# A change to a kernel

A Trainium2 kernel in raw Bass. Each change is traced through the code before it is run; then its result is given, and at the end why.

## The inputs

From the reference program:

~~~python
kernel_name = 'mk_prb_d2_jaxref_r8_4517a7'
~~~

The reference program's inputs, by name, type and shape:

~~~text
L0_attn_h: float32 [16, 256, 128]
L0_attn_Wqvk: float32 [128, 384]
L0_attn_Wo: float32 [128, 128]
L0_ffn_router_w: float32 [8, 128]
L0_ffn_router_b: float32 [8]
L0_ffn_W: float32 [8, 128, 256]
L0_ffn_V: float32 [8, 128, 256]
L0_ffn_W_out: float32 [8, 256, 128]
L1_attn_Wq: float32 [8, 16, 16]
L1_attn_Wk: float32 [8, 16, 16]
L1_attn_Wv: float32 [8, 16, 16]
L1_attn_W1: float32 [128, 128]
L1_attn_W2: float32 [128, 128]
L1_attn_gn_w: float32 [128]
L1_attn_gn_b: float32 [128]
L1_ffn_Wr: float32 [128, 8]
L1_ffn_br: float32 [8]
L1_ffn_W1: float32 [8, 128, 512]
L1_ffn_b1: float32 [8, 512]
L1_ffn_W2: float32 [8, 512, 128]
L1_ffn_b2: float32 [8, 128]
~~~

## The kernel

This version passes the check below. Parts that the changes do not touch are left out, as marked.

~~~python
from contextlib import ExitStack
import concourse.bass as bass
from concourse import mybir
F32 = mybir.dt.float32
F32R = mybir.dt.float32r
BF16 = mybir.dt.bfloat16
U32 = mybir.dt.uint32
ALU = mybir.AluOpType
ACT = mybir.ActivationFunctionType
AX = mybir.AxisListType
ds = bass.ds
P = 128
B, S, D = 16, 256, 128
N = B * S
NT = N // P
TB = S // P
EPS = 1e-5
H0, HD0 = 16, 8
# ... lines 19 to 26 left out
CLEARS = 8
# ... lines 28 to 31 left out
GH = 4
G0 = B * H0 // GH
G1 = B * H1 // GH
MIDDLE = 39
GPB0 = H0 // GH
RING = 8
# ... lines 38 to 41 left out
FIND = 21
# ... lines 43 to 50 left out
SLOT_ROWS = 64
# ... lines 52 to 61 left out
def build(nc, a, out):
    ctx = ExitStack()
    with ctx:
        def sb(name, shape, dt=F32, where=ctx):
            return where.enter_context(nc.sbuf_tensor(name, shape, dt))
# ... lines 67 to 72 left out
        ident = sb("ident", [P, P])
# ... lines 74 to 79 left out
        before = sb("before", [P, P], BF16)
# ... lines 81 to 98 left out
        era = ExitStack()
        w1_raw = sb("w1_raw", [P, 2 * P + PROJ1], where=era)
        y_top = sb("y_top", [P, NT, D], where=era)
        v_all = sb("v_all", [P, NT, H0 + 1, HD0], where=era)
# ... lines 103 to 132 left out
        y_sb = y_more[:, 0:ST, :]
        act_s = sb("act_s", [P, 2, FH0], where=era)
        act_t = sb("act_t", [P, 2, FH0], where=era)
        act_g = sb("act_g", [P, 2, 2, FH0], where=era)
# ... lines 137 to 143 stand in the diff
        k_st = sb("k_st", [P, PAIRS, GH, S], BF16, where=era)
        qk_p = sb("qk_p", [P, 4, PARTS0, S], BF16, where=era)
        qk_rest = sb("qk_rest", [P, 2, 2, S], where=era)
        with ExitStack() as part:
# ... lines 148 to 150 left out
        with ExitStack() as part:
            stats1 = sb("stats1", [P, NT, 6], where=part)
            o_ring = sb("o_ring", [P, 2, S], where=part)
# ... lines 154 to 158 left out
        era = ExitStack()
# ... lines 160 to 197 left out
        ps = ctx.enter_context(nc.psum_tensor("ps", [P, 8, 512], F32))
        x_in = [sem(f"x_in{c}") for c in range(len(ARRIVE) - 1)]
        w_in, late_in, experts_in = sem("w_in"), sem("late_in"), sem("experts_in")
        zeroed = sem("zeroed")
# ... lines 202 to 218 left out
        early_done, early_max, late_done, late_max = (sem(n) for n in ("early_done", "early_max", "late_done", "late_max"))
        early_left, st_right = sem("early_left"), sem("st_right")
        mtr_done, mneg_done = sem("mtr_done"), sem("mneg_done")
        mrow_in = [sem(f"mrow_in{r}") for r in range(4)]
        early_cut, late_cut = sem("early_cut"), sem("late_cut")
        st_done, exp_done, pv_done, o_evac = sem("st_done"), sem("exp_done"), sem("pv_done"), sem("o_evac")
        o_turned, wv_put, wv_mm = sem("o_turned"), sem("wv_put"), sem("wv_mm")
        inverted = sem("inverted")
        v_here = sem("v_here")
        rden_done = sem("rden_done")
        wvn_done, wo_mm, at_put, x_attn, x1_done = (sem(n) for n in ("wvn_done", "wo_mm", "at_put", "x_attn", "x1_done"))
# ... lines 230 to 257 left out
        def num(g): return g[0] * RING + g[1]
        def div(g, by): return g[0] * (RING // by) + g[1] // by
        def plus(g, k): return g[0], g[1] + k
        def at(g, size): return g[1] % size
        def known(g): return isinstance(g[0], int)
        def run_groups(slot, middle=None, tail=0):
            for n in range(G0 + tail):
# ... lines 265 to 268 left out
            for s in range(B + 1 + TAIL1):
                step(s)
        def pair_added(b):
# ... lines 272 to 279 stand in the diff
            return (g[1] - after) // 2 % 2
        def past(g, n):
            return not known(g) or num(g) >= n
        def due(g, after):
            if (g[1] - after) % 2 or not past(g, after) or known(g) and num(g) - after >= 2 * B:
                return None
            return div(plus(g, -after), 2)
        def within(g, total):
            return not known(g) or num(g) < total
# ... lines 289 to 319 left out
        EARLY, LATE = slice(0, NT * 3 // 4), slice(NT * 3 // 4, NT)
        TAIL0 = 6
        LAST = G0 + TAIL0 - 1
# ... lines 323 to 327 left out
        def ps_qk(u): return ps[:, 4 * u + 1, :]
        def ps_v(u): return ps[:, 4 * u + 3, 0:TB * (D + E)].rearrange("p (t c) -> p t c", t=TB)
        def ps_s(c): return ps[:, c, :]
# ... lines 331 to 337 stand in the diff
        ps_slots = ps[0:SLOT_ROWS, 7, S:S + 2 * SLOT_TILES]
        def ps_count(n): return ps[:, 7, n * S:(n + 1) * S]
        by_expert = [P, NT, E]
# ... lines 341 to 344 left out
        def _(sp):
# ... lines 346 to 373 left out
            sp.wait_ge(zeroed, 2)
            for u in range(2):
                sp.dma_start(k_st[u * HALF + R0:u * HALF + R0 + 1, :, :, :].rearrange("o r n t -> o (r n t)").rearrange("o (n t) -> o n t", t=P),
                             ones_h[0:PAIRS * GH * S // P, :]).then_inc(ones_row, 16)
            expert_weights = ((w_up, "w_up"), (w_dn, "w_dn"))
            def load_expert(which, e):
                w, name = expert_weights[which]
                sp.dma_start(w[:, ds(e, 1), :, :], a[name][:, ds(e, 1), :, :]).then_inc(experts_in, 16)
# ... lines 382 to 389 left out
            def move_max(g):
                r = at(g, RING)
                sp.wait_ge(mneg_done, num(g) + 1)
# ... lines 393 to 398 left out
            def clear(c):
                rows = y_tok.rearrange("(p r) d -> p (r d)", p=P).rearrange("p (c n k) -> p c n k", c=CLEARS, k=512)
                sp.dma_start(rows[:, c], zero[:, :].unsqueeze(1).broadcast_to([P, 2 * N * D // P // CLEARS // 512, 512])).then_inc(cleared, 16)
            def bring_experts(k, brought):
                sp.wait_ge(y_out, SLOTS // P * 16)
                for c, y in enumerate((y_top, y_more)):
                    sp.dma_start(y[:, ds(k * (NT // 8), NT // 8), :],
                                 y_tok[ds(k * (N // 8) + c * N, N // 8)].rearrange("(t p) d -> p t d", p=P)).then_inc(brought, 16)
            def slot(g):
# ... lines 408 to 417 left out
                if num(g) == 2 * E + 1:
                    sp.wait_ge(zeroed, 6)
# ... lines 420 to 426 left out
                if g[1] % 2 == 1 and within(plus(g, 7), G0):
                    far = plus(g, 7)
                    sp.wait_ge(st_done, num(g) + 1)
                    if at(far, GPB0) == 0:
                        wait_stored(div(far, GPB0))
# ... lines 432 to 436 left out
            def load_raw(name, e, u):
                sp.dma_start(w_raw[:, u, :], a[name][:, ds(e, 1), :].rearrange("p o f -> p (o f)")).then_inc(raw_in[u], 16)
            def load_first(e):
                sp.dma_start(w1_first[:, :], a["w1_first"][:, ds(e, 1), :].rearrange("p o f -> p (o f)")).then_inc(first_in, 16)
# ... lines 441 to 458 left out
            def load_gate(j, e):
                sp.dma_start(gate_b[:, e, :], gate_rows[e:e + 1, ds(j * BLK, BLK)].broadcast_to([P, BLK])).then_inc(gate_in[e], 16)
            def store(j):
                sp.wait_ge(x2_done, j + 1)
                sp.dma_start(out[ds(j * BLK, BLK)].rearrange("(t p) d -> p t d", p=P), x[:, ds(j * TPB, TPB), :]).then_inc(out_done, 16)
# ... lines 464 to 483 left out
        def _(pool):
# ... lines 485 to 487 left out
                pool.sem_inc(qk_stored[v], 16)
            nc.gpsimd.memset(eps[:, :], EPS).then_inc(zeroed, 1)
            nc.gpsimd.memset(ones_h[:, :], 1.0).then_inc(zeroed, 1)
# ... lines 491 to 498 stand in the diff
            def middle_parts(b, v):
                pool.wait_ge(qk_res, b + 1 + CREDIT)
                if not isinstance(b, int) or b >= 1:
# ... lines 502 to 504 left out
            def add_router_bias():
                pool.wait_ge(late_in, LATE_IN * 16)
                pool.wait_ge(v_put, B + CREDIT)
                nc.gpsimd.tensor_tensor(logits0[:, :, :], v_all[:, :, H0, :], rb0[:, :].unsqueeze(1).broadcast_to(by_expert), ALU.add).then_inc(route_p, 1)
            add_router_bias()
# ... lines 510 to 517 stand in the diff
            def weigh_best(c):
                pool.wait_ge(route_d, c + 1)
                nc.gpsimd.tensor_tensor(r_a[:, 1, :, :], r_a[:, 0, :, :], rank_e[:, :].unsqueeze(1).broadcast_to(by_expert), ALU.mult)\
                    .then_inc(route_p, 1)
# ... lines 522 to 529 left out
            def place_choices():
                pool.wait_ge(route_p, 5)
                both = [P, 2, NT, E]
                nc.gpsimd.tensor_tensor(r_a[:, :, :, :], picked[:, :, :, :], rank[:, :, :].unsqueeze(1).broadcast_to(both), ALU.mult).then_inc(route_p, 1)
# ... lines 534 to 539 left out
            def add_experts(b):
                pool.wait_ge(gathered[b // 2 % 2], b // 4 * 32 + 32)
                if b <= 12:
                    pool.wait_ge(x_attn, b + 1)
# ... lines 544 to 559 left out
            def slot(g):
# ... lines 561 to 574 left out
                if g[1] % GPB0 == 2 and past(g, GPB0 + 2) and within(plus(g, GPB0 - 2), G0):
                    pool.wait_ge(pv_done, num(g) - 2)
# ... lines 577 to 607 left out
            def step(b):
# ... lines 609 to 612 left out
                if b >= 1:
                    pool.wait_ge(z_a, b)
                    tiles = z[:, (b - 1) % 2, :, :]
                    nc.gpsimd.tensor_tensor(tiles, tiles, gn_w[:, :].unsqueeze(1).broadcast_to([P, TB, D]), ALU.mult).then_inc(z_b, 1)
# ... lines 617 to 629 left out
            for b in range(B + 1):
# ... lines 631 to 633 left out
                for k in ((0,), (1,), (2, 3), (4,), (5, 6), (7,))[b - 8] if 8 <= b < 14 else ():
                    pool.wait_ge(gates_done, k + 1)
                    tiles = slice(k * (NT // PARTS), (k + 1) * (NT // PARTS))
                    nc.gpsimd.tensor_tensor(order[:, tiles, :, :], order[:, tiles, :, :],
                                            p1[:, tiles, :].unsqueeze(2).broadcast_to([P, NT // PARTS, E, E]), ALU.mult).then_inc(gates_done, 1)
# ... lines 639 to 658 left out
        def _(act):
# ... lines 660 to 671 left out
            def parts0(b, v):
# ... lines 673 to 677 left out
                nc.scalar.activation(qk_p[:, v, 1:7:5, :], ps_qk(u).rearrange("p (c t) -> p c t", c=2), ACT.Copy).then_inc(qk_hi, 1)
                act.wait_ge(v_mm, b + 1 + CREDIT)
                nc.scalar.activation(v_all[:, ds(b * TB, TB), :, :].rearrange("p t h d -> p t (h d)"),
                                     ps_v(u), ACT.Copy).then_inc(v_put, 1)
                if more(b, 3):
                    normalise0(b + 3, (v + 3) % 4)
            act.wait_ge(zeroed, 1)
# ... lines 685 to 692 left out
            nc.scalar.activation(warm[:, :], eps[:, :], ACT.Exp)
            def negate_max(g):
                act.wait_ge(mtr_done, num(g) + 1)
# ... lines 696 to 725 stand in the diff
                    if past(g, 3):
                        act.wait_ge(pv_done, num(g) - 2)
                    nc.scalar.activation(probs[:, at(g, HELD), :, :], ps[:, 3:6, :], ACT.Exp, scale=float(D) ** -0.5)\
                      .then_inc(exp_done, 1)
                if 0 <= num(g) - MARK < 4:
                    mark_tokens(num(g) - MARK)
                if num(g) == G0:
                    deviation1(1, EARLY)
                if num(g) == G0 + 1:
                    act.wait_ge(rstd_ready, B + 2)
                    normalise(0, 0)
                if num(g) == G0 + 2:
                    normalise(1, 1)
                if num(g) == G0 + 3:
                    high_x(0, 0)
                if num(g) == LAST:
# ... lines 742 to 746 left out
            def middle():
                for c in range(SLOTS // 512):
                    act.wait_ge(xgt_mm, c + 1)
                    nc.scalar.activation(xgT[:, c * 512:(c + 1) * 512], ps[:, c, :], ACT.Copy).then_inc(xgt_put, 1)
# ... lines 751 to 769 left out
            def normalise(b, u):
                if not isinstance(b, int) or b >= 7:
                    act.wait_ge(rstd_ready, B + 4)
                for t in range(TB):
                    n = b * TB + t
                    nc.scalar.activation(xn1_ring[:, u, t, :], x[:, ds(n, 1), :].rearrange("p o c -> p (o c)"), ACT.Identity,
                                         bias=shift[:, ds(n, 1)], scale=rstd[:, ds(n, 1)]).then_inc(xn_second, 1)
            def high_x(b, v):
                act.wait_ge(tr_done, B + b + 1)
                nc.scalar.activation(r32(x_hl[:, 0, ds(b * S, S)]), ps_t1(v % 2), ACT.Copy).then_inc(xh_put, 1)
            run_groups(slot, middle, TAIL0)
            def parts(b, v):
                u = v % 2
                act.wait_ge(p1_mm, b + 1 + CREDIT)
                nc.scalar.activation(sg[:, ds(b * TB, TB), :], p1_both(u)[:, :, D + E:PROJ1], ACT.Silu).then_inc(sg_put, 1)
# ... lines 785 to 803 left out
            def halve(b):
# ... lines 805 to 807 left out
                nc.scalar.activation(q_odd[:, b % 2, :], qk1[:, b, 0, :], ACT.Copy, scale=odd_rows[:, 0:1]).then_inc(halved, 1)
            def evacuate1(b):
# ... lines 810 to 812 left out
                nc.scalar.activation(o1[:, :], ps_o1, ACT.Copy).then_inc(o1_evac, 1)
# ... lines 814 to 835 left out
            def step(s):
                if s < B:
                    act.wait_ge(s1_done, s + 1)
                    for i in (2 * s, 2 * s + 1):
                        if i >= 3:
                            act.wait_ge(pv1_done, i - 2)
                        nc.scalar.activation(sc[:, i % 3, :, 2 * P:3 * P].rearrange("p (c x) t -> p c x t", x=2), rectangle(i % 2), ACT.Copy).then_inc(copied, 1)
# ... lines 843 to 848 left out
                if s == B + 2:
                    act.wait_ge(gt_mm, 1)
                    nc.scalar.activation(gT[:, :], ps_o1, ACT.Copy).then_inc(gt_put, 1)
# ... lines 852 to 859 left out
                if s % 2 == 1 and s < B:
                    e = s // 2
                    act.wait_ge(centred, e + 1)
                    nc.scalar.activation(r32(w1_h[:, e, :]), w_raw[:, e % 2, :], ACT.Copy).then_inc(w1_hi, 1)
# ... lines 864 to 873 left out
        def _(dve):
            def moments_of(b, v):
                for t in range(TB):
                    nc.vector.bn_stats(stats[:, v, t, :], x[:, ds(b * TB + t, 1), :].rearrange("p o c -> p (o c)")).then_inc(stats_done, 1)
# ... lines 878 to 884 left out
            def scale_of(b, v):
# ... lines 886 to 889 left out
                nc.vector.reciprocal(rstd[:, some], std[:, some]).then_inc(rstd_ready, 1)
# ... lines 891 to 937 left out
            def mark_best(c):
# ... lines 939 to 942 left out
                nc.vector.tensor_tensor(r_a[:, 0, :, :], here, best[c].unsqueeze(2).broadcast_to(by_expert), ALU.is_equal).then_inc(route_d, 1)
# ... lines 944 to 958 left out
            def count_ahead():
# ... lines 960 to 962 left out
                nc.vector.tensor_tensor_scan(flat[1], carry[:, :, :].rearrange("p e t -> p (e t)"), flat[0], 0.0, ALU.mult, ALU.add).then_inc(route_d, 1)
# ... lines 964 to 973 left out
            def mark_tiles(n):
                some = slice(n * NT // 2, (n + 1) * NT // 2)
                shape = [P, NT // 2, SLOT_TILES]
                nc.vector.tensor_tensor(in_tile[:, some, :], tile_of.rearrange("p c t -> p (c t)")[:, some].unsqueeze(2).broadcast_to(shape),
                                        places[:, CAP // SLOT_ROWS:CAP // SLOT_ROWS + SLOT_TILES].unsqueeze(1).broadcast_to(shape), ALU.is_equal).then_inc(tiles_marked, 1)
            def mark_rows(n):
                some = slice(n * 2 * NT // MARKS, (n + 1) * 2 * NT // MARKS)
                shape = [P, 2 * NT // MARKS, SLOT_ROWS]
                nc.vector.tensor_tensor(of_row[:, some, :], row.rearrange("p c t -> p (c t)")[:, some].unsqueeze(2).broadcast_to(shape),
                                        places[:, 0:SLOT_ROWS].unsqueeze(1).broadcast_to(shape), ALU.is_equal).then_inc(rows_marked, 1)
            def take_slots():
                dve.wait_ge(slots_mm, 1)
                for half in range(2):
                    rows = slice(half * SLOT_ROWS, (half + 1) * SLOT_ROWS)
                    nc.vector.tensor_copy(found[rows, :, :], ps_slots.rearrange("p (u c k) -> p u c k", u=2, k=2)[:, :, :, half]).then_inc(slots_put, 1)
# ... lines 989 to 999 left out
            def take_weights():
                dve.wait_ge(expert_rows, ST * 16)
                nc.vector.tensor_tensor(p_both[:, 0, :], xg[:, :, D], which[:, 0, :], ALU.mult).then_inc(weighted, 1)
                nc.vector.tensor_tensor(p_both[:, 1, :], xg[:, :, D + 1], which[:, 1, :], ALU.mult).then_inc(weighted, 1)
                dve.wait_ge(weighted, 2)
                nc.vector.tensor_tensor(p_slot[:, :], p_both[:, 0, :], p_both[:, 1, :], ALU.add).then_inc(weighted, 1)
            def weigh_experts():
# ... lines 1007 to 1009 left out
                nc.vector.tensor_tensor(pick_p[:, 1, :], r_s[:, 1, 0, :], pick_p[:, 0, :], ALU.mult).then_inc(weights_here, 1)
# ... lines 1011 to 1022 left out
            def row_max_early(g):
                dve.wait_ge(early_done, num(g) + 1)
                first = 3 if ahead_of_all(g) else 0
                nc.vector.tensor_reduce(m8[:, at(g, 2), :, 0], ps[:, first, :].rearrange("p (h k) -> p h k", h=GH), AX.X, ALU.max).then_inc(early_max, 1)
# ... lines 1027 to 1041 left out
            def stats_of(b):
                dve.wait_ge(x1_half, (b + 1) * 2)
                dve.wait_ge(x_attn, b + 1)
                for t in range(b * TB, (b + 1) * TB):
                    nc.vector.bn_stats(stats1[:, t, :], x[:, t, :]).then_inc(x1_done, 1)
            def slot(g):
                n = num(g)
                ahead_of_it = within(plus(g, 2), G0) and n != MIDDLE
                if ahead_of_it:
                    row_max_late(plus(g, 2))
                if n == COUNT:
# ... lines 1053 to 1060 stand in the diff
                    if attention_added(b) == n:
                        add_attention(b)
                if n == FIND + 1:
                    index_out()
# ... lines 1065 to 1087 left out
                if n == G0 + 4:
# ... lines 1089 to 1092 left out
            def shift_of(n, tiles):
                dve.wait_ge(std_ready, B // 2 + n)
                nc.vector.reciprocal(rstd[:, tiles], std[:, tiles]).then_inc(rstd_ready, 1)
                dve.wait_ge(rstd_ready, B + 2 * n - 1)
                nc.vector.scalar_tensor_tensor(out=shift[:, tiles], in0=moments[:, tiles, 0], scalar=-1.0, in1=rstd[:, tiles],
                                               op0=ALU.mult, op1=ALU.mult).then_inc(rstd_ready, 1)
# ... lines 1099 to 1117 stand in the diff
                nc.vector.tensor_tensor(tiles, tiles, ps_at0.rearrange("p (t c) -> p t c", t=TB), ALU.add).then_inc(x_attn, 1)
            def middle():
                row_max((0, MIDDLE + 2))
                take_weights()
                for e in range(E):
# ... lines 1123 to 1125 left out
                    nc.vector.tensor_tensor(act_t[:, :, :].rearrange("p c t -> p (c t)"), ps[:, 2 + e % 2, :],
                                            act_s[:, :, :].rearrange("p c t -> p (c t)"), ALU.mult).then_inc(gate_s, 1)
# ... lines 1128 to 1130 left out
                    nc.vector.tensor_tensor(act_g[:, e % 2, :, :].rearrange("p c t -> p (c t)"), ps[:, e % 2, :],
                                            act_t[:, :, :].rearrange("p c t -> p (c t)"), ALU.mult).then_inc(gated, 1)
# ... lines 1133 to 1140 left out
            def parts(b, v):
                u = v % 2
                dve.wait_ge(qk1_mm, b + 1)
                nc.vector.tensor_tensor(qk1[:, ds(b, 1), :, :].rearrange("p o c t -> p (o c) t"), ps_qk1(u).rearrange("p (c t) -> p c t", c=2),
                                        gam[:, :, :], ALU.mult).then_inc(qk1_put, 1)
                dve.wait_ge(sg_put, b + 1)
                nc.vector.tensor_copy(v1[:, ds(b * TB, TB), :], p1_both(u)[:, :, 0:D + E]).then_inc(lg1_put, 1)
# ... lines 1148 to 1154 left out
            def normalise_heads(b):
# ... lines 1156 to 1160 left out
                nc.vector.reciprocal(rs1[:, b % 2, :, :], sd1[:, b % 2, :, :]).then_inc(rden_done, 1)
                dve.wait_ge(rden_done, b + 1)
                nc.vector.tensor_tensor(z[:, b % 2, :, :].rearrange("p t (h d) -> p t h d", h=H1),
                                        ret[:, b % 2, :, :].rearrange("p t (h d) -> p t h d", h=H1),
                                        rs1[:, b % 2, :, :].unsqueeze(3).broadcast_to([P, TB, H1, HD1]), ALU.mult).then_inc(z_a, 1)
            def add_retention(b):
                dve.wait_ge(wo_mm, B + b + 1)
                tiles = x[:, b * TB:(b + 1) * TB, :]
                nc.vector.tensor_tensor(tiles, tiles, ps_at1.rearrange("p (t c) -> p t c", t=TB), ALU.add).then_inc(x_attn, 1)
# ... lines 1170 to 1174 left out
            def heads_step(s):
                if s < B:
                    dve.wait_ge(s1_done, s + 1)
                    for i in (2 * s, 2 * s + 1):
                        if i >= 3:
                            dve.wait_ge(pv1_done, i - 2)
                        nc.vector.tensor_tensor(sc[:, i % 3, :, 0:2 * P].rearrange("p h (j t) -> p h j t", t=P), diagonal(i % 2),
                                                upto[:, :].unsqueeze(1).unsqueeze(1).broadcast_to([P, GH, 2, P]), ALU.mult).then_inc(masked, 1)
# ... lines 1183 to 1240 left out
            def keep_experts():
# ... lines 1242 to 1244 left out
                nc.vector.tensor_tensor(gates[:, :, :], up_to, p1[:, :, :], ALU.mult).then_inc(gates_done, 1)
            run_steps(heads_step)
            def gate_expert(j, e):
# ... lines 1248 to 1256 left out
                nc.vector.scalar_tensor_tensor(out=acc[:, :] if e == 0 else yt[:, e % 2, :], in0=ps[:, 4 + e % 2, :], scalar=b2[:, e:e + 1],
                                               in1=gate_b[:, e, :], op0=ALU.add, op1=ALU.mult).then_inc(yv, 1)
# ... lines 1259 to 1262 left out
            dve.wait_ge(x_attn, 2 * B)
# ... lines 1264 to 1282 left out
        def _(pe):
# ... lines 1284 to 1309 left out
            def keep_on(bank, n):
                for _ in range(n):
                    nc.tensor.matmul(ps[:, bank, :].rearrange("p (h k) -> p h k", h=GH), ident_h[:, :],
                                     mask_qk[:, :].unsqueeze(1).broadcast_to([P, GH, P]), start=True, stop=True, skip_group_check=True)
            def stacks(g, u, n, rows):
                r = at(g, RING)
                return (st[u * HALF:u * HALF + rows, r // 2, r % 2 * 2 + n, :] for st in (q_st, k_st))
            def before_it(g): return 1 if num(g) == 2 else num(g)
# ... lines 1318 to 1324 stand in the diff
                if past(g, 2):
                    pe.wait_ge(late_max, before_it(g))
                for c in (1, 2):
                    nc.tensor.matmul(scores_at(g)(c).rearrange("p (h k) -> p h k", h=2)[:, :, P:S], ident_h[:, :],
                                     mask_qk[:, :].unsqueeze(1).broadcast_to([P, 2, P]), start=True, stop=False, skip_group_check=True)
            def early(g, u, n):
                qs, ks = stacks(g, u, n, R0)
                h = 2 * u + n
                return nc.tensor.matmul(scores_at(g)(0)[:, h * P:(h + 1) * P], qs[:, 0:P], ks[:, 0:P], start=False, stop=True, skip_group_check=True)
# ... lines 1334 to 1336 left out
            def turned_first(g, u, n):
                qs, ks = stacks(g, u, n, R0 + 1)
                return nc.tensor.matmul(ps_st(1 + u)[:, n * S:(n + 1) * S], ks[:, 0:P], qs[:, :], start=True, stop=True, skip_group_check=True)
# ... lines 1340 to 1343 left out
            def scores_alone(g):
                if at(g, RING) % 2 == 0:
                    pe.wait_ge(stack_in[at(g, RING) // 2], div(g, RING) * 64 + 64)
# ... lines 1347 to 1359 left out
            def scores(g):
                far = plus(g, 3)
                both = within(far, G0)
                if both:
                    if at(far, RING) % 2 == 0:
                        pe.wait_ge(stack_in[at(far, RING) // 2], div(far, RING) * 64 + 64)
                    for n in range(2):
                        for u in range(2):
                            last = late(far, u, n)
                    last.then_inc(late_done, 1)
                if past(g, 1):
                    pe.wait_ge(exp_done, num(g))
                else:
# ... lines 1373 to 1378 stand in the diff
                    right = turned_second(g, 1, n)
# ... lines 1380 to 1388 stand in the diff
                for n in range(2):
                    if both:
                        right = early(far, 1, n)
                    left = turned_second(g, 0, n)
                if both:
                    right.then_inc(early_done, 1)
                left.then_inc(st_done, 1)
            def turn_max(g):
                pe.wait_ge(late_max, num(g) + 1)
                pe.wait_ge(early_max, num(g) + 1)
                if past(g, 1):
                    pe.wait_ge(mneg_done, num(g))
                nc.tensor.transpose(ps_m, m8[:, at(g, 2), :, :].rearrange("p h t -> p (h t)"), ident[:, :]).then_inc(mtr_done, 1)
            def weigh(g):
                k, u, n = at(g, GPB0), at(g, RING) // GPB0, num(g) + 2
# ... lines 1404 to 1423 stand in the diff
                for n, lhs in enumerate((before, ones_h)):
                    last = nc.tensor.matmul(ps_count(n), lhs[:, :], chosen[:, :, :].rearrange("p t e -> p (t e)"), start=True, stop=True)
                last.then_inc(counted, 1)
            for n in range(3):
# ... lines 1428 to 1437 stand in the diff
                if n == COUNT:
# ... lines 1439 to 1444 stand in the diff
                    keep_on(7, 2)
                if n == FIND + 1:
                    pe.wait_ge(slots_put, 2)
# ... lines 1448 to 1473 stand in the diff
                    transposes(1, 1)
                if n == LAST:
                    pe.wait_ge(consts_ready, 6)
                    pe.wait_ge(exp_done, G0)
            def transposes(b, u):
                pe.wait_ge(xn_second, (b + 1) * TB)
                pe.wait_ge(xl_put, b + 1)
                for t in range(TB):
                    last = nc.tensor.transpose(ps_t1(u)[:, t * P:(t + 1) * P], xn1_ring[:, u, t, :], ident[:, :])
# ... lines 1483 to 1487 left out
            def products(b, v):
# ... lines 1489 to 1496 left out
                if b == 1:
                    pe.wait_ge(x_attn, B)
# ... lines 1499 to 1501 left out
            def find_slots():
                pe.wait_ge(rows_marked, MARKS)
                pe.wait_ge(tiles_known, 8)
                for n in range(2 * NT):
# ... lines 1506 to 1526 stand in the diff
                for t in range(TB):
                    last = nc.tensor.matmul(ps_at0[:, t * P:(t + 1) * P], wvn[:, b % 2, t * P:(t + 1) * P], w_o[:, :], start=True, stop=True)
                last.then_inc(wo_mm, 1)
            def middle():
# ... lines 1531 to 1534 left out
                pe.wait_ge(early_max, n + 3)
# ... lines 1536 to 1571 left out
            def scores1(s):
# ... lines 1573 to 1577 left out
                def product(k, h):
                    odd, key, query = ((0, 1, 1), (0, 0, 0), (1, 1, 1), (1, 0, 0), (0, 0, 1), (1, 0, 1))[k]
                    rows = slice(32 * h, 32 * h + (2 * HD1 if odd else HD1))
# ... lines 1581 to 1592 left out
            def weigh1(s, k):
                pe.wait_ge(masked, 2 * s + 1 + k)
                pe.wait_ge(copied, 2 * s + 1 + k)
                if k == 0:
# ... lines 1597 to 1599 left out
                    if s >= 4:
                        pe.wait_ge(x_attn, B + s - 3)
# ... lines 1602 to 1623 left out
            def project1(b):
                pe.wait_ge(zt_put, b + 1)
                pe.wait_ge(o1_evac, min(b + 4, B))
                if b >= 1:
                    pe.wait_ge(x_attn, B + b)
# ... lines 1629 to 1634 left out
            def hidden(j, m):
# ... lines 1636 to 1646 left out
                three(ps[:, m % 4, :], [w[:, e, c * P:(c + 1) * P] for w in (w1_h, w1_l)],
                      [x_hl[:, i, ds(j * BLK, BLK)] for i in range(2)]).then_inc(h_mm, 1)
            def step(s):
# ... lines 1650 to 1660 left out
                if s == B + 2:
                    pe.wait_ge(gates_done, PARTS + 2)
                    pe.wait_ge(x_attn, 2 * B - 2)
# ... lines 1664 to 1709 left out
def kernel(**inputs):
# ... lines 1711 to 1719 left out
    return r.results[0]["out_0"].reshape(B, S, D)
def prepare(inputs, np):
    i = {k: np.ascontiguousarray(v) for k, v in inputs.items()}
    at = np.arange(P)
    tables = np.zeros((P, 2, P), np.float32)
    tables[:, 0, :] = np.where(at[None, :] > at[:, None], np.float32(NEG), np.float32(0))
    tables[:, 1, :] = (at[:, None] < at[None, :])
    ex = np.arange(E)
    gamma = (1.0 - np.exp(np.linspace(np.log(1.0 / 512.0), np.log(1.0 / 32.0), H1))).astype(np.float32).astype(np.float64)
    place = np.arange(S)
    gam = np.stack([np.repeat(gamma[:, None] ** k, HD1, axis=0) for k in (place[None, :], -place[None, :])], axis=1)
# ... lines 1731 to 1737 stand in the diff
            m[h, :, h, :] = w[h]
        return m.reshape(P, P)
    qvk = i["L0_attn_Wqvk"]
    return {
        "h": np.ascontiguousarray(i["L0_attn_h"].reshape(NT, P, D).transpose(1, 0, 2)),
        "ident": np.eye(P, dtype=np.float32),
        "tables": tables,
        "upto": (at[:, None] <= at[None, :]).astype(np.float32),
        "w_q": by_depth(qvk[:, 0:D]),
        "w_k": by_depth(qvk[:, 2 * D:3 * D]),
        "w_vr": np.concatenate([qvk[:, D:2 * D], i["L0_ffn_router_w"].T], axis=1),
# ... lines 1749 to 1767 left out
~~~

## The check

Each version is built for the chip and then run in the instruction-level simulator with its race detector on. The run must end, and the outputs must be finite and agree with the reference within bounds. A version can fail by a data race, a semaphore race, a deadlock, NaN or inf, wrong values, a read of memory that it has not written, or a refusal by the build. The simulator fills memory that was never written with NaN and refuses most reads of bytes that still belong to an earlier tile.

## Change 1, to the kernel above

~~~diff
--- before.py
+++ after.py
@@ -137,7 +137,7 @@
         wv_tok = sb("wv_tok", [P, 2, TB, D], where=era)
         wvn = sb("wvn", [P, 2, S], where=era)
         rden = sb("rden", [P, 2, TB, 2 * GH], where=era)
-        v_ring = sb("v_ring", [P, 2, TB, H0, 2 * HD0], where=era)
+        v_ring = sb("v_ring", [P, 2, TB, H0 // 2, 6 * HD0], where=era)
         m8 = sb("m8", [P, 2, GH, TB], where=era)
         m_neg = sb("m_neg", [2 * GH, 4, P], BF16, where=era)
         q_st = sb("q_st", [P, PAIRS, GH, S], BF16, where=era)
@@ -272,8 +272,8 @@
             return BRING + 2 + 6 * b // 5
         def pair_counted(b):
             return BRING + 4 + 6 * b // 5 if b <= 12 else 4 * b + 10 - (b == B - 1)
-        def heads_turned(b, t):
-            return 4 * b + 8 + (t if b < B - 2 else 0)
+        def heads_turned(b):
+            return 4 * b + 8
         def attention_added(b):
             return 4 * b + 10 if b < B - 1 else LAST
         def half_ring(g, after):
@@ -331,7 +331,7 @@
         def ps_st(c): return ps[:, 3 + c, :]
         def ahead_of_all(g): return known(g) and num(g) == 1
         ps_o = ps[:, 6, 0:S]
-        ps_m = ps[0:2 * GH, 6, S:S + P]
+        ps_m = ps[0:2 * GH, 0, 0:P]
         def ps_heads(t): return ps[:, 6, 2 * S - (t + 1) * P:2 * S - t * P]
         ps_tok = ps[:, 7, 0:S]
         ps_at0 = ps[:, 7, S:2 * S]
@@ -491,8 +491,10 @@
             nc.gpsimd.memset(carry[:, :, 1:NT], 1.0).then_inc(zeroed, 1)
             nc.gpsimd.memset(carry[:, :, 0:1], 0.0).then_inc(zeroed, 1)
             nc.gpsimd.memset(zero[:, :], 0.0).then_inc(zeroed, 1)
-            nc.gpsimd.memset(v_ring[:, :, :, :, :], 1.0).then_inc(zeroed, 1)
+            nc.gpsimd.memset(v_ring[:, :, :, :, :], 0.0).then_inc(zeroed, 1)
             pool.wait_ge(zeroed, 6)
+            nc.gpsimd.memset(v_ring.rearrange("p u t i c -> p (u t i) c")[:, :, HD0:5 * HD0 + 1:4 * HD0], 1.0).then_inc(zeroed, 1)
+            pool.wait_ge(zeroed, 7)
             def low0(b, v):
                 pool.wait_ge(qk_mid, b + 1)
                 nc.gpsimd.tensor_tensor(qk_p[:, v, 3:5, :], qk_rest[:, v % 2, :, :], qk_p[:, v, 2:6:3, :], ALU.subtract).then_inc(qk_lo, 1)
@@ -510,8 +512,8 @@
             low0(B - 1, 3)
             def put_values(b, u):
                 for t in range(TB):
-                    last = nc.gpsimd.tensor_copy(v_ring[:, u, t, :, 0:HD0],
-                                                 v_all[:, ds(b * TB + t, 1), 0:H0, :].rearrange("p o h d -> p (o h) d"))
+                    last = nc.gpsimd.tensor_copy(v_ring[:, u, t, :, :].rearrange("p i (k d) -> p i k d", d=HD0)[:, :, 0:5:4, :],
+                                                 v_all[:, ds(b * TB + t, 1), 0:H0, :].rearrange("p o (i k) d -> p (o i) k d", k=2))
                 last.then_inc(v_here, 1)
             for u in range(2):
                 put_values(u, u)
@@ -696,30 +698,30 @@
                 if past(g, 4):
                     act.wait_ge(mrow_in[at(g, 4)], div(g, 4) * 16)
                 nc.scalar.activation(m_neg[:, at(g, 4), :], ps_m, ACT.Copy, scale=-1.0).then_inc(mneg_done, 1)
-            def evacuate(g):
-                act.wait_ge(pv_done, num(g) + 1)
-                if past(g, 2):
-                    act.wait_ge(o_turned, num(g) - 1)
-                nc.scalar.activation(o_ring[:, at(g, 2), :], ps_o, ACT.Copy).then_inc(o_evac, 1)
+            def evacuate_pair(i):
+                act.wait_ge(pv_done, 2 * i + 2)
+                if i >= 2:
+                    act.wait_ge(o_turned, i - 1)
+                nc.scalar.activation(o_ring[:, i % 2, :], ps_o, ACT.Copy).then_inc(o_evac, 1)
             def mark_tokens(n):
                 act.wait_ge(tiles_marked, n + 1)
                 some = slice(n * NT // 2, (n + 1) * NT // 2)
                 nc.scalar.activation(of_tile[:, some, 0, :], in_tile[:, some, :], ACT.Copy, scale=places[:, P + 2 * NT:P + 2 * NT + 1]).then_inc(tiles_known, 1)
             def put_heads0(b, t):
-                act.wait_ge(wv_mm, 2 * b + t + 1 if b < B - 2 else 2 * b + 2)
+                act.wait_ge(wv_mm, 2 * b + t + 1)
                 if b >= 2:
                     act.wait_ge(wo_mm, b - 1)
-                nc.scalar.activation(wvn[:, b % 2, t * P:(t + 1) * P], ps_heads(t if b >= B - 2 else 0), ACT.Copy).then_inc(wvn_done, 1)
+                nc.scalar.activation(wvn[:, b % 2, t * P:(t + 1) * P], ps_heads(t), ACT.Copy).then_inc(wvn_done, 1)
             for n in range(2):
                 negate_max((0, n))
             def slot(g):
                 if within(plus(g, 2), G0):
                     negate_max(plus(g, 2))
-                if past(g, 3) and within(plus(g, -3), G0):
-                    evacuate(plus(g, -3))
+                if num(g) % 2 == 0 and 4 <= num(g) <= G0 + 2:
+                    evacuate_pair(num(g) // 2 - 2)
                 for b in range(B):
-                    for t in range(TB):
-                        if heads_turned(b, t) == num(g):
+                    if heads_turned(b) == num(g):
+                        for t in range(TB):
                             put_heads0(b, t)
                 if within(g, G0):
                     act.wait_ge(st_done, num(g) + 1)
@@ -1053,8 +1055,8 @@
                     take_counts()
                 if ahead_of_it:
                     row_max_early(plus(g, 2))
-                if n >= 5 and n % 2 == 1 and within(plus(g, -5), G0):
-                    divide_pair(plus(g, -5))
+                if n % 2 == 1 and 5 <= n <= G0 + 3:
+                    divide_pair((n - 5) // 2)
                 if n == FIND:
                     take_slots()
                 for b in range(B):
@@ -1099,19 +1101,18 @@
             def low_x(b, v):
                 dve.wait_ge(xh_put, b + 1)
                 nc.vector.tensor_tensor(r32(x_hl[:, 1, ds(b * S, S)]), ps_t1(v % 2), x_hl[:, 0, ds(b * S, S)], ALU.subtract).then_inc(xl_put, 1)
-            def divide_pair(g):
-                k, u, n = at(g, GPB0), at(g, RING) // GPB0, num(g) // 2
-                dve.wait_ge(o_turned, num(g) + 2)
-                if k == 0 and past(g, 8):
-                    dve.wait_ge(wv_mm, 2 * div(g, GPB0) - 2)
+            def divide_pair(i):
+                b, half = divmod(i, 2)
+                dve.wait_ge(o_turned, i + 1)
+                if half == 0 and b >= 2:
+                    dve.wait_ge(wv_mm, 2 * b - 2)
                 heads = ps_tok.rearrange("p (t h r) -> p t h r", t=TB, h=2 * GH)
-                nc.vector.reciprocal(rden[:, n % 2, :, :], heads[:, :, :, HD0]).then_inc(inverted, 1)
-                dve.wait_ge(inverted, n + 1)
-                nc.vector.tensor_tensor(wv_tok[:, u, :, k * GH * HD0:(k + 2) * GH * HD0].rearrange("p t (h d) -> p t h d", h=2 * GH),
-                                        heads[:, :, :, 0:HD0], rden[:, n % 2, :, :].unsqueeze(3).broadcast_to([P, TB, 2 * GH, HD0]), ALU.mult).then_inc(wv_put, 1)
+                nc.vector.reciprocal(rden[:, i % 2, :, :], heads[:, :, :, HD0]).then_inc(inverted, 1)
+                dve.wait_ge(inverted, i + 1)
+                nc.vector.tensor_tensor(wv_tok[:, b % 2, :, half * D // 2:(half + 1) * D // 2].rearrange("p t (h d) -> p t h d", h=2 * GH),
+                                        heads[:, :, :, 0:HD0], rden[:, i % 2, :, :].unsqueeze(3).broadcast_to([P, TB, 2 * GH, HD0]), ALU.mult).then_inc(wv_put, 1)
             def add_attention(b):
                 dve.wait_ge(wo_mm, b + 1)
-                dve.wait_ge(o_turned, min(4 * b + 7, G0))
                 if b > 12:
                     dve.wait_ge(x1_half, (b + 1) * 2)
                 tiles = x[:, ds(b * TB, TB), :]
@@ -1318,7 +1319,7 @@
             def scores_at(g): return ps_st if ahead_of_all(g) else ps_s
             def mask_early(g):
                 if past(g, 2):
-                    pe.wait_ge(early_max, before_it(g))
+                    pe.wait_ge(mneg_done, num(g))
                 nc.tensor.matmul(scores_at(g)(0).rearrange("p (h k) -> p h k", h=GH), ident_h[:, :],
                                  mask_qk[:, :].unsqueeze(1).broadcast_to([P, GH, P]), start=True, stop=False, skip_group_check=True)
             def mask_late(g):
@@ -1373,6 +1374,10 @@
                     pe.wait_ge(late_max, 2)
                     pe.wait_ge(early_max, 2)
                 pe.wait_ge(mrow_in[at(g, 4)], div(g, 4) * 16 + 16)
+                for u in range(2):
+                    turned_first(g, u, 0)
+                if both:
+                    mask_early(far)
                 for n in range(2):
                     if both:
                         left = early(far, 0, n)
@@ -1380,9 +1385,8 @@
                 if both:
                     left.then_inc(early_left, 1)
                 right.then_inc(st_right, 1)
-                for n in range(2):
-                    for u in range(2):
-                        turned_first(g, u, n)
+                for u in range(2):
+                    turned_first(g, u, 1)
                 if both:
                     pe.wait_ge(early_left, num(far) + 1)
                 pe.wait_ge(st_right, num(g) + 1)
@@ -1404,20 +1408,20 @@
                 pe.wait_ge(early_cut, num(g) + 1)
                 if k == 0:
                     pe.wait_ge(v_here, div(g, GPB0) + 1)
-                if past(g, 1):
-                    pe.wait_ge(o_evac, num(g))
-                pe.wait_ge(mneg_done, min(n + 3, G0))
-                if n >= 8 and n % GPB0 < TB:
-                    pe.wait_ge(wvn_done, (n - 8) // GPB0 * TB + (n % GPB0 + 1 if n < G0 else TB))
+                if num(g) % 2 == 0 and num(g) >= 2:
+                    pe.wait_ge(o_evac, num(g) // 2)
+                if n >= 8 and n % GPB0 == 0:
+                    pe.wait_ge(wvn_done, (n - 8) // GPB0 * TB + TB)
+                rows = slice(k % 2 * 2 * HD0, k % 2 * 2 * HD0 + 4 * HD0)
                 for h in range(GH):
-                    nc.tensor.matmul(ps_o[32 * h:32 * h + 2 * HD0, :], v_ring[:, u, 0, k * GH + h, :],
+                    nc.tensor.matmul(ps_o[32 * h:32 * h + 4 * HD0, :], v_ring[:, u, 0, k // 2 * GH + h, rows],
                                      probs[:, at(g, HELD), 1 + h // 2, h % 2 * S:(h % 2 + 1) * S],
-                                     start=True, stop=False, skip_group_check=True)
+                                     start=(k % 2 == 0), stop=False, skip_group_check=True)
                 pe.wait_ge(late_cut, num(g) + 1)
                 for h in range(GH):
-                    last = nc.tensor.matmul(ps_o[32 * h:32 * h + 2 * HD0, P:S], v_ring[:, u, 1, k * GH + h, :],
+                    last = nc.tensor.matmul(ps_o[32 * h:32 * h + 4 * HD0, P:S], v_ring[:, u, 1, k // 2 * GH + h, rows],
                                             probs[:, at(g, HELD), 0, h * P:(h + 1) * P],
-                                            start=False, stop=True, skip_group_check=True)
+                                            start=False, stop=(k % 2 == 1), skip_group_check=True)
                 last.then_inc(pv_done, 1)
             def count():
                 pe.wait_ge(counted, 1)
@@ -1428,10 +1432,13 @@
                 if n == 1:
                     pe.wait_ge(qk_res, B + CREDIT)
                     pe.wait_ge(v_put, B + CREDIT)
+                if n == 2:
+                    turn_max((0, 1))
+                    keep_on(7, 2)
                 scores_alone((0, n))
-                if n:
+                if n == 1:
                     keep_on(7, 2)
-                    turn_max((0, n - 1))
+                    turn_max((0, 0))
                     keep_on(7, 2)
             def slot(g):
                 n, k = num(g), g[1] % GPB0
@@ -1439,6 +1446,11 @@
                     count()
                 if n < 2:
                     keep_on(7, 3)
+                if n == FIND:
+                    pe.wait_ge(wv_put, (FIND - 5) // 2)
+                    find_slots()
+                if n % 2 == 1 and 5 <= n <= G0 + 3:
+                    turn_out((n - 5) // 2)
                 if within(plus(g, 3), G0):
                     mask_late(plus(g, 3))
                 if n < 2:
@@ -1448,26 +1460,18 @@
                 for b in range(B):
                     if attention_added(b) == n:
                         attention_out(b)
-                    for t in range(TB):
-                        if heads_turned(b, t) == n:
-                            turn_heads(b, t)
+                    if heads_turned(b) == n:
+                        turn_heads(b)
                 if n == COUNT:
                     pe.wait_ge(counted, 3)
-                if n == FIND:
-                    pe.wait_ge(wv_put, (FIND - 4) // 2)
-                    find_slots()
-                if past(g, 4) and within(plus(g, -4), G0):
-                    turn_out(plus(g, -4))
                 if within(plus(g, 2), G0):
                     turn_max(plus(g, 2))
-                if within(plus(g, 3), G0):
-                    mask_early(plus(g, 3))
                 if within(g, G0):
                     scores(g)
                 if past(g, 2) and within(plus(g, -2), G0):
                     weigh(plus(g, -2))
                 if n == G0 + 1:
-                    pe.wait_ge(early_max, G0)
+                    pe.wait_ge(mneg_done, G0)
                     transposes(0, 0)
                 if n == G0 + 3:
                     pe.wait_ge(late_max, G0)
@@ -1506,21 +1510,21 @@
                     last = nc.tensor.matmul(ps_slots, of_row[:, n, :], of_tile[:, n, :, :].rearrange("p u c -> p (u c)"),
                                             start=(n == 0), stop=(n == 2 * NT - 1), skip_group_check=True)
                 last.then_inc(slots_mm, 1)
-            def turn_out(g):
-                pe.wait_ge(o_evac, num(g) + 1)
-                if g[1] % 2 == 0 and past(g, 2):
-                    pe.wait_ge(wv_put, num(g) // 2)
-                if g[1] % GPB0 == 3 and past(g, 7):
-                    pe.wait_ge(x_attn, div(plus(g, -7), GPB0) + 1)
+            def turn_out(i):
+                pe.wait_ge(o_evac, i + 1)
+                if i >= 1:
+                    pe.wait_ge(wv_put, i)
+                if i % 2 == 1 and i >= 3:
+                    pe.wait_ge(x_attn, (i - 3) // 2 + 1)
                 for t in range(TB):
-                    last = nc.tensor.matmul(ps_tok.rearrange("p (t k c) -> p t k c", t=TB, k=2)[:, t, g[1] % 2, :], o_ring[:, at(g, 2), t * P:(t + 1) * P],
-                                            ident[:, :].rearrange("p (h k r) -> p h k r", k=2, r=2 * HD0)[:, :, 0, :], start=True, stop=True)
+                    last = nc.tensor.transpose(ps_tok[:, t * P:(t + 1) * P], o_ring[:, i % 2, t * P:(t + 1) * P], ident[:, :])
                 last.then_inc(o_turned, 1)
-            def turn_heads(b, t):
+            def turn_heads(b):
                 pe.wait_ge(wv_put, (b + 1) * GPB0 // 2)
-                if heads_turned(b, t) >= G0 - 2:
-                    pe.wait_ge(o_evac, min(heads_turned(b, t) - 2, G0))
-                nc.tensor.transpose(ps_heads(t if b >= B - 2 else 0), wv_tok[:, b % 2, t, :], ident[:, :]).then_inc(wv_mm, 1)
+                if heads_turned(b) >= G0 - 2:
+                    pe.wait_ge(o_evac, min(heads_turned(b) // 2 - 1, G0 // 2))
+                for t in range(TB):
+                    nc.tensor.transpose(ps_heads(t), wv_tok[:, b % 2, t, :], ident[:, :]).then_inc(wv_mm, 1)
             def attention_out(b):
                 pe.wait_ge(wvn_done, TB * (b + 1))
                 pe.wait_ge(wv_put, min(2 * b + 3, G0 // 2))
@@ -1731,7 +1735,7 @@
     def rows(v):
         return np.ascontiguousarray(np.broadcast_to(v, (P,) + v.shape))
     def by_depth(w):
-        return np.ascontiguousarray(w.reshape(P, 2, 2, 2, 2, HD0).transpose(0, 5, 1, 3, 2, 4).reshape(P, P))
+        return np.ascontiguousarray(w.reshape(P, 2, 2, 2, 2, HD0).transpose(0, 5, 1, 2, 4, 3).reshape(P, P))
     def diagonal(w):
         m = np.zeros((H1, HD1, H1, HD1), np.float32)
         for h in range(H1):
~~~

### Trace

1. Hunks in order.
 - `v_ring` becomes [P,2,2,8,48]. `heads_turned` loses `t`. `ps_m` moves from bank 6 to bank 0, columns 0:128.
 - Pool: `v_ring` is zeroed, then ones go to columns 8 and 40 (`zeroed` reaches 7). `put_values` interleaves heads.
 - ACT: `evacuate_pair` replaces `evacuate` (`o_evac` counts pairs). `put_heads0` waits 2b+t+1 for every b and reads `ps_heads(t)`.
 - DVE: `divide_pair(i)` counts pairs. `add_attention` loses its `o_turned` wait.
 - PE: `mask_early` waits `mneg_done` and moves into `scores`. `turned_first` is split. `weigh` accumulates two groups in `ps_o`. `turn_max`, `find_slots` and `turn_out` move. `turn_heads` does both transposes in one slot.
 - Host: `by_depth` permutes heads differently.

2. Constants: G0=64, GPB0=4, TB=2, LAST=64+6-1=69. A `v_ring` row holds head A at 0:8, a one at 8, zeros, head B at 32:40, a one at 40, zeros to 47. Even k takes 0:32, so values land on output rows 0..7 and the denominator on 8. Odd k takes 16:48, so values land on 16..23 and the denominator on 24. `heads[..., HD0]` with r=16 reads columns 8 and 24. All 32 rows are written. Layout closes.

3. Do the host weights match? `put_values` splits heads as `(i k)`, so group k and lane h hold head 8(k//2)+2h+k%2, with h=2u+n. That is 8a+4u+2n+parity. The device layout is (a,u,parity,n), which in reshape axes is 1,2,4,3, the new transpose. `divide_pair` then writes heads in natural order at half*64. Closed.

4. Who writes `v_ring` first? The zero memset, a wait `zeroed`>=6, the ones memset, a wait of 7, then `put_values`. The slice 8:41:32 gives 8 and 40. Copy operands are [P,8,2,8] on both sides. SP's wait of 6 is still reached. The buffer grows from 4096 to 6144 bytes per partition; the total cannot be formed from the printed lines.

5. Does accumulation over two groups survive? The Trainium skill's PSUM page says a first-matmul flag clears the bits of a whole bank in the written quadrants. Pair (2i,2i+1) is weighed at slots 2i+2 and 2i+3. `turn_heads` writes bank 6 at slot 4b+8, an even slot, before `weigh` starts group 4b+6. No transpose into bank 6 falls between an even and an odd `weigh`, since `ps_m` has left that bank. Closed.

6. Does `ps_m` in bank 0 harm the early scores? At slot g, `turn_max(g+2)` waits `early_max`>=g+3, so the bank-0 scores of g+2 are already reduced. `mask_early(g+3)` then waits `mneg_done`>=g+3, after ACT has read `ps_m`, and the early products follow it. In the prelude `turn_max(0)` follows `scores_alone(1)`, which uses banks 3 to 5; `turn_max(1)` comes before `scores_alone(2)`, whose mask waits `mneg_done`>=2. There is no cycle: ACT's `negate_max(g+2)` opens its slot g and needs only `turn_max(g+2)`, earlier on PE. The middle's writes to bank 0 are in left-out lines.

7. Pair waits: `evacuate_pair(0)` at slot 4 needs `pv_done`>=2, given at PE slot 3. `turn_out(0)` at slot 5 needs `o_evac`>=1. `divide_pair(0)` at slot 5 needs `o_turned`>=1. Last: `evacuate_pair(31)` at slot 66 needs 64, `turn_out(31)` and `divide_pair(31)` are at slot 67, and `turn_heads(15)` at 68 needs `wv_put`>=32. No deadlock.

8. Bank 7: `turn_out(i)` waits `wv_put`>=i, and for odd i `x_attn`>=(i-3)//2+1. `add_attention(b)` reads at slot 4b+10 after `attention_out(b)`, which itself waited `wv_put`>=2b+3. The next `turn_out`, i=2b+3 at slot 4b+11, waits `x_attn`>=b+1. In this new order the removed `o_turned` wait is not needed. At slot 21 `find_slots` precedes `turn_out(8)`; DVE runs `divide_pair(8)` (`o_turned`>=9) before `take_slots`, so that read is ordered as well. Closed.

9. Bank 6, ACT against PE. `turn_heads(b)` now does `nc.tensor.transpose(ps_heads(t), ...).then_inc(wv_mm, 1)` twice in a row, into columns 384:512 and 256:384 of the same bank. `put_heads0(b, 0)` waits only `wv_mm`>=2b+1. Can ACT read the t=0 half while PE writes the t=1 half? For a middle trip, b=5, slot 28: ACT first runs `negate_max(30)`, which waits `mtr_done`>=31. PE issues `turn_max(30)` after both transposes, and the Trainium skill's TensorE page says matmuls complete in program order. So both are finished. This holds while `within(plus(g, 2), G0)`, that is 4b+10<64, b<=13. It also orders `evacuate_pair(2b+2)` after the transposes.

10. Last trips. b=14, slot 64: `within(66)` is false, so ACT runs no `negate_max`. ACT runs `evacuate_pair(30)` (`pv_done`>=62), then `put_heads0(14, 0)` with `wv_mm`>=29. PE: `turn_heads(14)` waits `wv_put`>=30 and `o_evac`>=min(31,32)=31, then transposes t=0 (`wv_mm`=29) and t=1 (`wv_mm`=30). After 29 ACT may read bank 6, columns 384:512, all partitions, while PE writes columns 256:384 of bank 6, all partitions. The other wait, `wo_mm`>=13, concerns an older batch. Nothing orders the two. b=15, slot 68, repeats it with 31 and 32.

11. Does a read of other columns count? The PSUM page says a TensorE write and a ScalarE read of one bank and quadrant collide even at disjoint columns. The removed expression waited `2 * b + 2` exactly for b>=B-2, where both transposes share a slot; that condition is gone. The wait `wvn_done` in `weigh` protects only later writes, not the second transpose.

12. Remaining: `turned_first(g,u,0)` sits after the `exp_done` and `mrow_in` waits, and uses banks 4 and 5 by u; `mask_early` and both early halves stay ordered, the second half by `early_left`. No fault.

13. The arithmetic, pairing and counts hold. The one break is the unordered bank-6 access at slots 64 and 68: present in the ordering on every schedule, though whether the two overlap in time depends on ACT's start. A race detector that covers PSUM banks is expected to report it, first at b=14. The forecast is a data race.

Verdict before the run: it fails with a data race (chance of passing: 14 in 100).

### Result

The version failed with a data race.

~~~text
PsumBankConflict: PSUM bank conflict (core 0): Activation READ(ps) and the earlier PE WRITE(ps) both use PSUM bank 6, partitions 0-31, and nothing orders them: the earlier instruction is PE instruction #2152 and engine Activation is only synchronized with PE instructions through #2151.
Prior Instruction I-8382 :  PE Matmult out=[dt.float32@ps_set+3328:[[4096, 128], [1, 128]]] in=[dt.float32@ident_set:[[128, 128], [1, 128]], dt.float32@wv_tok_set+128:[[512, 128], [1, 128]]] start_tensor_calc=True stop_tensor_calc=True is_transpose=True tile_size=(128, 128) tile_position=(0, 0)  update:S[wv_mm]++1
Current Instruction I-2292 : ACT Activation wait:S[wo_mm]>=13 out=[dt.float32@wvn_set:[[512, 128], [1, 128]]] in=[dt.float32@ps_set+3456:[[4096, 128], [1, 128]], 0, 1, 0] func=ActivationFunctionType.Copy  update:S[wvn_done]++1
~~~

## Trying a fix

Step 10 found this fault. PE #2152, I-8382, is the t=1 transpose of `turn_heads(14)`, at offset 3328 of `ps`; I-2292 reads offset 3456 in bank 6 for t=0, its `wo_mm` wait at 13, ordered only through #2151. `put_heads0` must wait for both transposes, also at b=15.

~~~diff
--- before.py
+++ after.py
@@ -709,5 +709,5 @@
                 nc.scalar.activation(of_tile[:, some, 0, :], in_tile[:, some, :], ACT.Copy, scale=places[:, P + 2 * NT:P + 2 * NT + 1]).then_inc(tiles_known, 1)
             def put_heads0(b, t):
-                act.wait_ge(wv_mm, 2 * b + t + 1)
+                act.wait_ge(wv_mm, 2 * b + 2)
                 if b >= 2:
                     act.wait_ge(wo_mm, b - 1)
~~~

Both reads of a batch now wait for `wv_mm` 2b+2, which the second transpose gives: 30 at slot 64, 32 at slot 68. PE issues both transposes together, and neither waits for `wvn_done` of that batch, so no cycle appears. No count or buffer changes. The remaining risk is a second fault that the first hid, in the last slots or in the middle's use of bank 0, whose writes are in left-out lines. Chance of passing: 80 in 100.

The patched version failed with a data race.

~~~text
RaceCondition: Single-core race (core 0)
WRITE(xn1_ring) without proper synchronization with prior op READ(probs) which is PE instruction #2156, but this WRITE is only synchronized with PE instructions through #2152.
Prior Instruction I-8389 :  PE Matmult out=[dt.float32@ps_set+396288:[[4096, 32], [1, 256]]] in=[dt.float32@probs_set+4352:[[4608, 128], [1, 256]], dt.float32@v_ring_set+1104:[[1536, 128], [1, 32]]] start_tensor_calc=True stop_tensor_calc=False tile_size=(128, 32) tile_position=(0, 96) 
Current Instruction I-2299 : ACT Activation wait:S[rstd_ready]>=18 out=[dt.float32@xn1_ring_set:[[512, 128], [1, 128]]] in=[dt.float32@x_set:[[4096, 128], [1, 128]], dt.float32@shift_set:[[32, 128], [1, 1]], dt.float32@rstd_set:[[32, 128], [1, 1]], 0] func=ActivationFunctionType.Identity  update:S[xn_second]++1
~~~

### A second try, on top of the first

The bank 6 conflict is gone; a second race that it hid now shows. PE #2156, I-8389, reads `probs` at offset 4352: with rows of 4608, that is held index 2, plane 2, second half, so group 62, h=3, in `weigh` at slot 64. I-2299 is `normalise(0, 0)` at slot 65, waiting `rstd_ready` at 18; `xn1_ring` likely reuses those bytes. The kernel's `evacuate(62)` at slot 65 waited `pv_done` 63 before it. The change's `evacuate_pair` runs only at even slots, so ACT's last such wait is 62, from pair 30. The new PE bound, #2152, is the second transpose. A repair must restore 63 before `normalise(0, 0)`. At slot 66 `evacuate_pair(31)` already waits for 64 before `normalise(1, 1)`.

~~~diff
--- before.py
+++ after.py
@@ -735,4 +735,5 @@
                     deviation1(1, EARLY)
                 if num(g) == G0 + 1:
+                    act.wait_ge(pv_done, G0 - 1)
                     act.wait_ge(rstd_ready, B + 2)
                     normalise(0, 0)
~~~

The wait for 63 covers all of `weigh(62)`. That product needs `o_evac` 31 and `wvn_done` 30, both given by ACT at slot 64, so no cycle is seen. Group 63 uses held index 0, far below the bytes named. The risk is the larger `v_ring`, which likely shifts later buffers of the first era against those of the second, so another reuse could lack an order; those lines are left out. Chance of passing: 66 in 100.

The patched version passed the check.

The run confirms both waits together: the bank 6 conflict and the `probs` race are gone. Each wait adds a real order, so the patch cures both faults. It gives up the overlap of the t=0 copy with the second transpose at slots 64 and 68, and of `normalise(0, 0)` with the product of group 62. The `pv_done` line was not run without the first wait, and the patched version was not run on a chip.

## Why change 1 failed

Two orders were lost. The first fault falls under the Trainium skill's PSUM page: a TensorE write and a ScalarE read of one bank and quadrant collide, even at disjoint columns. Before the change, `put_heads0` waited for `2 * b + 2` in the last two batches, where both transposes shared a slot; earlier batches turned one half per slot. On a chip, an overlap ends with status 1004 and mostly wrong read data. That harm was not run here.

The second fault falls under a plainer rule: a buffer that takes over the bytes of another may be written only after the last access to those bytes under the old buffer has completed. The per-group `evacuate` gave that order to `xn1_ring` as a side effect, since its `pv_done` wait stood in every slot from 3 to `G0 + 2`. Waiting once per pair preserves the order for `ps_o` but skips slot 65. The restored wait names the product whose operand `normalise(0, 0)` overwrites.

The trace in hindsight. The forecast of a data race was right. Steps 9 to 11 decided the first fault, and they hold: step 9 showed that `negate_max` covers the weak wait through b=13, step 10 found slot 64 bare, and step 11 supplied the bank rule.

Step 13's "The one break" is false. With the bank conflict mended, the next run reported a race of `xn1_ring` against `probs`. Step 7 counted the pair waits for deadlock only; no step listed what else the dropped per-group `pv_done` waits ordered. The patched version passed with that order put back.

Step 6's "needs only `turn_max(g+2)`" is loose, since `negate_max` also waits `mrow_in` for the group four earlier; `scores(g-2)` has already waited for that count on PE, so there is still no cycle. Step 10's repeat at slot 68 (31 against 32) was not reported by any run, and the same patched line covers it. Where `xn1_ring` and `probs` are placed rests on left-out lines; the message shows that they overlap with the larger `v_ring`, and whether they did so before the change cannot be told from the printed lines.

To carry over. When a change puts two PE writes to halves of one PSUM bank back to back, check that each read of one half by another engine, in a quadrant that the write of the other half touches, is ordered against that write as well, by its own wait or by another. Check the last trips separately, where a guard such as `within(plus(g, 2), G0)` removes a wait that covered the earlier ones. When a wait per group becomes a wait per pair, list every later access that relied on the dropped waits, including writes to buffers that reuse the same bytes.
